# A change to a kernel

A Trainium2 kernel in raw Bass. Each change is traced through the code before it is run; then its result is given, and at the end why.

## The inputs

From the reference program:

~~~python
kernel_name = 'mk_audio_tower_d1_tok_audfeat256_r4_b8ccdb'
~~~

The reference program's inputs, by name, type and shape:

~~~text
x: float32 [128, 375, 64]
L0_tok_A_log: float32 [3, 64, 64]
L0_tok_D: float32 [3, 64]
L0_tok_W_dbc: float32 [3, 129, 64]
L0_tok_W_dt: float32 [3, 64, 1]
L0_tok_b_dt: float32 [3, 64]
L0_attn_Wqkv: float32 [192, 64]
L0_attn_bqkv: float32 [192]
L0_attn_Wproj: float32 [64, 64]
L0_attn_bproj: float32 [64]
L0_attn_temperature: float32 [1, 8, 1, 1]
L0_ffn_router_w1: float32 [64, 32]
L0_ffn_router_b1: float32 [32]
L0_ffn_router_w2: float32 [32, 6]
L0_ffn_router_b2: float32 [6]
L0_ffn_expert_w1: float32 [6, 64, 64]
L0_ffn_expert_b1: float32 [6, 64]
L0_ffn_expert_w2: float32 [6, 64, 64]
L0_ffn_expert_b2: float32 [6, 64]
L0_ffn_expert_w3: float32 [6, 64, 64]
L0_ffn_expert_b3: float32 [6, 64]
~~~

## The kernel

This version passes the check below. Parts that the changes do not touch are left out, as marked.

~~~python
from contextlib import ExitStack
from math import prod
import concourse.bass as bass
from concourse import mybir
ALU = mybir.AluOpType
ACT = mybir.ActivationFunctionType
F32 = mybir.dt.float32
BF16 = mybir.dt.bfloat16
I32 = mybir.dt.int32
AX_X = mybir.AxisListType.X
P = 128
UNDERFLOW = -87.5
CLAMP = 40.0
OVERFLOW = 2.0 ** 60
LN_EPS = 1e-5
NORM_EPS = 1e-12
LN2 = 0.6931471805599453
def audio_tower(nc, x, A_log, Dp, W_dbc, W_dt, b_dt, Wqkv, bqkv, Wproj, bproj, temperature,
                r_w1, r_b1, r_w2, r_b2, e_w1, e_b1, e_w2, e_b2, e_w3, e_b3, out):
    NBATCH, _, E = x.shape
    LAYERS, _, NS = A_log.shape
    H = temperature.shape[1]
    HD = E // H
    NX, _, HID = e_w1.shape
    RH = r_w1.shape[1]
    TOUT = out.shape[1]
    T = [TOUT << (LAYERS - 1 - l) for l in range(LAYERS)]
    GB = 8
    NPAIR = GB // 2
    NG = NBATCH // GB
    COLS = 4 * TOUT
    UNITS = {"A": 0, "B": 0, "C": 1, "D": 2}
    NBANK = {"A": 2, "B": 2, "C": 2, "D": 1}
    WIDE = {"A": COLS, "B": COLS, "C": COLS, "D": COLS // 2}
    FLAG = {"A": 0, "B": 1, "C": 2, "D": 3}
    XJ = 3
    XP = T[0] // XJ
    NEP = NX // 2
# ... lines 39 to 41 left out
    with ctx:
        LINE, GRAIN = 64, 32
        laid = [0]
        def sb(name, shape, dt=F32):
            laid[0] += -(-prod(shape[1:]) * {F32: 4, BF16: 2, I32: 4}[dt] // GRAIN) * GRAIN
            return ctx.enter_context(nc.sbuf_tensor(name, shape, dt))
        def lined(name, shape, dt=F32):
            if laid[0] % LINE:
                sb(f"{name}_gap", [P, GRAIN // 4])
            return sb(name, shape, dt)
        sems = {}
        def sem(name):
            if name not in sems:
                sems[name] = ctx.enter_context(nc.semaphore(name))
            return sems[name]
        ring = ctx.enter_context(nc.psum_tensor("ring", [P, 8, 512], F32))
# ... lines 58 to 97 left out
        least = sb("least", [P, 4])
        decay = lined("decay", [P, LAYERS, NS])
        decay_max = sb("decay_max", [P, LAYERS])
        nbdt_col = sb("nbdt_col", [P, LAYERS])
# ... lines 102 to 122 left out
        GROWS = 9 * NX
# ... lines 124 to 126 left out
        def per_unit(name, extra=0):
            return {u: sb(f"{name}_{u}", [P, NBANK[u] * COLS + extra]) for u in UNITS}
        xin = {u: lined(f"xin_{u}", [XP, 2, XJ, 2, E]) for u in "AB"}
        xs = {u: lined(f"x_{u}", [P, 3, -(-WIDE[u] // 16) * 16])[:, :, 0:WIDE[u]] for u in UNITS}
        soft = per_unit("soft")
        quad = per_unit("quad", 1)
# ... lines 133 to 138 left out
        seen = sb("seen", [P, 4, NG])
        rows = {u: sb(f"rows_{u}", [P, WIDE[u] // 2]) for u in UNITS}
        rows_hi, rows_three = ({u: sb(f"rows_{n}_{u}", [P, WIDE[u] // 2], BF16) for u in UNITS}
                                         for n in ("hi", "three"))
        rows_left = {u: sb(f"rows_left_{u}", [P, WIDE[u] // 2]) for u in UNITS}
        gen_w = sb("gen_w", [P, 2, P])
        gen_a = sb("gen_a", [P, 1])
        h_in = [sb(f"h_in{i}", [P, COLS]) for i in range(2)]
        h_mid = [sb(f"h_mid{i}", [P, COLS]) for i in range(2)]
        KROW = 96
        HEAD = HD + 1
# ... lines 150 to 156 left out
        q_exp = sb("q_exp", [P, NPAIR, 4, TOUT])
        v1 = sb("v1", [KROW + 1, NPAIR, 2 * H, 32])
        pm = [[sb(f"pm{b}{h}", [KROW + 1, 2, 4, TOUT]) for h in range(2)] for b in range(2)]
        yT = sb("yT", [P, NPAIR, 2 * TOUT])
        y_rec = lined("y_rec", [P, 2 * TOUT])
        attT = lined("attT", [P, NPAIR, 2, TOUT])
        rh = sb("rh", [P, COLS])
        oh0 = sb("oh0", [TOUT, GB, NX])
        oh1 = sb("oh1", [TOUT, GB, NX])
        st = sb("st", [TOUT, 8, GB])
        logit, prob, rest, key, ties, both = (sb(n, [TOUT, GB, NX]) for n in ("logit", "prob", "rest", "key", "ties", "both"))
        tie_sum = sb("tie_sum", [TOUT, 1])
        gate = sb("gate", [TOUT, GB, NX])
        gate_rest = sb("gate_rest", [TOUT, GB, NX])
        gate_part = sb("gate_part", [TOUT, GB, E], BF16)
        gateT = sb("gateT", [P, COLS], BF16)
        fin = lined("fin", [P, COLS])
        hid1 = sb("hid1", [P, 2, COLS])
        hid2 = sb("hid2", [P, 2, COLS])
        hidw = [lined(f"hidw{k}", [P, 2, COLS]) for k in range(NEP)]
        WE = LAYERS * 2 * E
        w_bc = hidw[0][:].rearrange("p b c -> p (b c)")[:, 0:WE].rearrange("p (l k e) -> p l k e", l=LAYERS, k=2)
        w_c0 = hidw[1][0:NS, 0, 0:LAYERS * E].rearrange("p (l e) -> p l e", l=LAYERS)
        cols_in = hidw[2][0:4 * LAYERS, 0, 0:P]
        wqkv_in, wv_in = (fin[0:r, P * i:P * i + P].rearrange("p (k e) -> p k e", k=2) for i, r in enumerate((P, E)))
        wp_in = y_rec[0:E, 0:P].rearrange("p (j c) -> p j c", j=4)
        b3, b3_one, b3_left = (attT[:, i].rearrange("p a n -> p (a n)")[:, 0:E] for i in range(3))
        b3_mask_in = attT[:, 3].rearrange("p a n -> p (a n)")[:, 0:16]
        b3_in = attT[0:NX, 0].rearrange("p a n -> p (a n)")[:, E:2 * E]
        b3_to = attT[0:NX, 3].rearrange("p a n -> p (a n)")[:, 16:16 + P]
        osb = lined("osb", [TOUT, GB, E])
        flag_f = sb("flag_f", [1, 1])
        flag_sum = sb("flag_sum", [P, 1])
        flag_i = sb("flag_i", [1, 1], I32)
        ORDER = {
            "pe": ("prep.w0:0/0 A.xT:0/2 prep.w1:0/1 A.row:0/0 B.xT:0/2 B.row:0/2 prep.qkvp:0/0 A.z:0/2 B.dpre:0/4 B.z:0/6 "
                    "A.dpre:0/2 prep.w2:0/0 B.s:0/2 B.b:0/6 B.xT:1/0 A.s:0/4 B.c:0/2 B.row:1/0 A.b:0/4 B.dpre:1/6 A.xT:1/0 "
                    "B.z:1/6 A.c:0/2 B.b:1/0 prep.cen:0/4 A.row:1/5 C.row:0/0 B.s:1/6 A.z:1/0 B.c:1/4 C.dpre:0/4 C.z:0/2 "
                    "A.dpre:1/4 B.xT:2/0 C.b:0/6 C.s:0/2 B.row:2/0 A.b:1/4 C.c:0/0 A.s:1/6 B.dpre:2/2 A.xT:2/0 A.c:1/2 B.z:2/6 "
                    "D.row:0/0 A.row:2/1 B.b:2/4 B.s:2/6 D.dpre:0/2 B.xT:3/2 B.c:2/0 D.z:0/6 C.row:1/3 A.z:2/4 A.dpre:2/2 D.b:0/0 "
                    "D.s:0/6 C.dpre:1/2 C.z:1/4! A.s:2/6! B.row:3/4! C.s:1/2 C.b:1/0! D.c:0/4! B.dpre:3/6 A.xT:3/4! C.c:1/0! "
                    "A.b:2/4! A.row:3/6 att.cen:0/1! att.var:0/3 A.c:2/0! B.b:3/2! att.rs:0/4! B.z:3/6! D.row:1/0 att.qk:0/4 "
                    "D.dpre:1/4 B.s:3/6 C.row:2/0 att.n2:0/1 A.dpre:3/2 B.c:3/0! D.z:1/6! A.z:3/4! C.dpre:2/0! att.nq:0/2 "
                    "C.z:2/6! D.b:1/4! D.s:1/0! B.xT:4/2! C.b:2/2! B.row:4/4! D.c:1/0! att.v:0/5! A.s:3/6! att.s0:0/0,4 "
                    "B.dpre:4/4! C.c:2/2! A.xT:4/0! C.s:2/4! att.cen:1/6! att.y0:0/2! att.s2:0/0,6! A.b:3/2! att.var:1/4! "
                    "att.s1:0/6,4! att.y2:0/0 D.row:2/1 A.c:3/2! att.rs:1/6! att.y1:0/4 B.b:4/2! B.z:4/0! D.dpre:2/4 att.qk:1/6 "
                    "att.s3:0/4,0! C.row:3/7 B.c:4/2! B.s:4/0! A.row:4/5! D.z:2/3! att.n2:1/6 att.y3:0/7! C.dpre:3/2 D.s:2/4 "
                    "D.b:2/6! att.v:1/1! att.nrow:0/0! att.nq:1/2 B.xT:5/4! att.nb0:0/6 att.nb1:0/0! C.z:3/2! A.dpre:4/4! "
                    "C.b:3/6! B.row:5/0! att.proj:0/1 att.s0:1/4,2 C.s:3/0! ffn.cen:0/4! D.c:2/6! att.y0:1/2 A.z:4/4! "
                    "att.s2:1/2,6! C.c:3/0! A.s:4/4 att.cen:2/6! B.dpre:5/0! ffn.var:0/2! att.var:2/3 A.xT:5/6! A.b:4/0! "
                    "ffn.rs:0/2 att.rs:2/4 D.row:3/6! att.y2:1/7! B.z:5/2! ffn.rh:0/6! A.row:5/5! A.c:4/6! D.dpre:3/4! B.b:5/0! "
                    "att.qk:2/2! att.s1:1/6,4! B.s:5/2! ffn.h1_0:0/6! att.n2:2/0! ffn.lg:0/1! D.z:3/4! C.row:4/0! att.y1:1/2! "
                    "att.s3:1/4,6! ffn.h2_0:0/2! att.nq:2/6! C.dpre:4/0 C.z:4/4! att.y3:1/6! D.b:3/0! B.c:5/4! att.v:2/7! "
                    "B.xT:6/2! D.s:3/4! att.nrow:1/6 ffn.gT:0/7! C.b:4/0! A.dpre:5/2! B.row:6/7! ffn.h1_1:0/4! A.z:5/2! "
                    "att.nb0:1/6! att.s0:2/0,4! att.nb1:1/6! ffn.g_0:0/2! C.s:4/0! D.c:3/6! ffn.h2_1:0/4! ffn.h1_2:0/2! "
                    "att.proj:1/7! A.s:5/4! B.dpre:6/2! ffn.cen:1/6 A.xT:6/0! C.c:4/2! att.cen:3/6! A.b:5/4! ffn.g_1:0/6! "
                    "ffn.var:1/2! att.var:3/3! att.y0:2/1! A.row:6/0 ffn.h2_2:0/6! att.s2:2/0,2! att.rs:3/4! ffn.rs:1/6 A.c:5/2! "
                    "att.qk:3/4 ffn.g_2:0/0! ffn.rh:1/6 att.y2:2/3! att.s1:2/4,0! B.b:6/2! D.row:4/6! ffn.lg:1/7 B.z:6/0! "
                    "D.z:4/4! att.y1:2/7! D.dpre:4/0! C.row:5/6 att.n2:3/4! ffn.h1_0:1/0! att.s3:2/4,2! ffn.o:0/6! C.dpre:5/4 "
                    "D.s:4/2! B.s:6/0! att.y3:2/6! ffn.h2_0:1/4! C.z:5/6! att.nq:3/2! B.c:6/0! att.nrow:2/4! B.xT:7/6! "
                    "att.nb1:2/2 att.nb0:2/4 A.dpre:6/0! D.b:4/2! C.b:5/6! ffn.oT:0/4! ffn.gT:1/5! ffn.h1_1:1/0! att.v:3/5! "
                    "B.row:7/3! ffn.g_0:1/0! att.proj:2/4! att.s0:3/6,2! D.c:4/0! C.s:5/4! ffn.h2_1:1/0! B.dpre:7/6! A.z:6/2! "
                    "ffn.cen:2/0! C.c:5/4! att.cen:4/6! ffn.g_1:1/2! A.s:6/0! ffn.h1_2:1/4! A.b:6/2! ffn.var:2/7! att.y0:3/6! "
                    "att.var:4/7! A.xT:7/4! att.s2:3/6,0! att.rs:4/4! ffn.rs:2/2! A.c:6/6! att.qk:4/4 B.b:7/2! att.y2:3/0 "
                    "A.row:7/1! att.s1:3/4,6! B.z:7/0! ffn.h2_2:1/4! ffn.rh:2/2! ffn.g_2:1/6! C.row:6/0! att.n2:4/1 D.row:5/2! "
                    "att.y1:3/3! ffn.lg:2/5! att.s3:3/2,6! D.dpre:5/0 ffn.o:1/4 att.y3:3/3 B.c:7/0! ffn.h1_0:2/6! C.z:6/4! "
                    "A.dpre:7/2! B.s:7/0! D.z:5/6! ffn.h2_0:2/4! att.nq:4/2! att.nrow:3/7! C.dpre:6/4! D.b:5/0! ffn.oT:1/6! "
                    "att.v:4/7! att.nb1:3/4! att.nb0:3/2! D.s:5/0! ffn.gT:2/6! B.xT:8/4! ffn.g_0:2/6 ffn.h1_1:2/2! C.b:6/0! "
                    "att.s0:4/4,6! B.row:8/2! att.proj:3/3! A.z:7/6! D.c:5/0! C.c:6/4! ffn.cen:3/2 ffn.h2_1:2/0! C.s:6/2! "
# ... lines 226 to 229 left out
                    "att.y2:4/4! att.y3:4/5! att.v:5/4! B.c:8/2! ffn.h2_0:3/0 D.s:6/6! ffn.h1_1:3/4! att.nq:5/2! ffn.gT:3/0 "
                    "att.nrow:4/1! A.dpre:8/4! ffn.g_0:3/6 C.s:7/2! ffn.oT:2/1! att.nb0:4/6! att.nb1:4/4! B.xT:9/0! C.b:7/6! "
                    "att.proj:4/4 B.row:9/3! ffn.h2_1:3/0! att.s0:5/2,4! D.c:6/0! A.z:8/6! ffn.h1_2:3/0! ffn.g_1:3/2! B.dpre:9/4! "
                    "A.s:8/6 ffn.cen:4/0! att.cen:6/2 A.b:8/4! A.xT:9/0! att.var:6/2 C.c:7/6! A.row:9/3 ffn.var:4/0! att.y0:5/1! "
                    "att.s2:5/6,2! att.rs:6/0 ffn.h2_2:3/4! ffn.rs:4/6! att.qk:6/0 A.c:8/2! ffn.rh:4/6 B.z:9/4! B.b:9/6! "
                    "D.row:7/2! att.y2:5/3! att.s1:5/4,0! att.n2:6/2! ffn.lg:4/3! ffn.g_2:3/0! D.dpre:7/6! att.y1:5/4 C.row:8/5 "
                    "att.s3:5/0,6! ffn.o:3/4! A.dpre:9/2 D.z:7/6! B.s:9/0! ffn.h1_0:4/4! att.y3:5/3! ffn.oT:3/2! C.dpre:8/4! "
                    "D.s:7/6 D.b:7/0! att.nrow:5/3 att.v:6/2! ffn.gT:4/3! att.nq:6/4! C.z:8/6! ffn.h2_0:4/2! B.c:9/4! "
                    "ffn.h1_1:4/0! att.nb0:5/6! att.nb1:5/2! C.b:8/4! B.xT:10/6! att.s0:6/0,2! B.row:10/6 att.proj:5/7! "
# ... lines 239 to 242 left out
                    "att.s3:6/6,0! ffn.h1_0:5/4! ffn.o:4/3! D.dpre:8/6 att.nq:7/1 att.y3:6/3! A.dpre:10/4! D.s:8/6! C.dpre:9/0! "
                    "C.z:9/2! B.s:10/4! att.nrow:6/0! ffn.h2_0:5/2! D.b:8/6! att.nb1:6/0 B.xT:11/2! ffn.gT:5/5! ffn.oT:4/4! "
                    "C.b:9/0! att.nb0:6/2! B.row:11/4! att.v:7/7! D.c:8/2! ffn.h1_1:5/4! ffn.g_0:5/6! att.proj:6/0! B.c:10/2! "
                    "att.s0:7/4,6! A.z:10/2! ffn.cen:6/0 C.s:9/6! att.cen:8/4 B.dpre:11/2! A.s:10/0! ffn.h2_1:5/4! C.c:9/2! "
# ... lines 247 to 250 left out
                    "ffn.gT:6/7 ffn.h2_0:6/2! D.b:9/0! D.s:9/6! att.nrow:7/4! A.dpre:11/2! ffn.h1_1:6/4! att.nb0:7/6 att.nb1:7/0! "
                    "B.xT:12/2! D.c:9/0! C.b:10/4! C.z:10/6! A.z:11/0! ffn.oT:5/3! att.v:8/2! B.row:12/6! att.proj:7/7! "
                    "att.s0:8/4,2! ffn.g_0:6/0! C.s:10/6! ffn.cen:7/4! att.cen:9/0! ffn.h2_1:6/2! ffn.h1_2:6/4! A.s:11/0! "
                    "B.dpre:12/2! att.y0:8/6! A.xT:12/4! C.c:10/6! att.s2:8/2,0! A.b:11/4! att.var:9/6! ffn.var:7/7! ffn.g_1:6/2! "
# ... lines 255 to 257 left out
                    "att.y3:8/2! att.v:9/3! D.b:10/0! ffn.h2_0:7/6! att.nq:9/4 ffn.gT:7/3! att.nrow:8/2 A.dpre:12/0! B.c:12/6! "
                    "B.xT:13/2! ffn.g_0:7/4! ffn.h1_1:7/0! C.b:11/6! ffn.oT:6/2! att.nb1:8/4! att.nb0:8/0! D.c:10/2! "
                    "ffn.h2_1:7/4! A.z:12/0! att.proj:8/2! B.row:13/3! att.s0:9/6,4! C.c:11/2! A.s:12/0 att.cen:10/4! "
                    "ffn.cen:8/2! C.s:11/6! B.dpre:13/4 A.xT:13/2! ffn.h1_2:7/0! ffn.g_1:7/4! A.row:13/2 ffn.var:8/3! A.b:12/6! "
                    "att.y0:9/0! att.var:10/1! ffn.h2_2:7/4! att.s2:9/2,0! att.rs:10/4! ffn.rs:8/6! A.c:12/0! att.qk:10/4 "
                    "ffn.g_2:7/6! B.b:13/0! ffn.rh:8/2! att.s1:9/6,4! ffn.lg:8/2 att.n2:10/3 B.z:13/6! D.row:11/0! att.y1:9/2! "
                    "C.row:12/4 att.s3:9/6,0! att.y2:9/2! B.s:13/4! D.dpre:11/6! ffn.o:7/3! att.y3:9/2 D.z:11/6! C.dpre:12/4 "
                    "D.b:11/0! ffn.h1_0:8/2! att.nq:10/6! att.nrow:9/4! ffn.oT:7/5! ffn.gT:8/1 D.s:11/2! ffn.h2_0:8/6! "
                    "att.nb0:9/4 att.nb1:9/0! A.dpre:13/2! B.c:13/6! C.z:12/4! ffn.h1_1:8/0! C.b:12/6! B.xT:14/2! att.v:10/5! "
                    "att.proj:9/4! ffn.g_0:8/2! B.row:14/0! A.z:13/6! ffn.h2_1:8/4! D.c:11/0! C.s:12/2! ffn.cen:9/6! "
# ... lines 268 to 271 left out
                    "D.dpre:12/4! att.nq:11/6 att.y3:10/2! B.c:14/0! C.dpre:13/4! C.z:13/6! att.nrow:10/3 D.z:12/0! B.s:14/4! "
                    "A.dpre:14/6! att.nb0:10/2 ffn.oT:8/0! ffn.gT:9/1 att.nb1:10/6! D.s:12/2! D.b:12/0! ffn.h2_0:9/4! att.v:11/7! "
                    "ffn.g_0:9/4! B.xT:15/0! C.b:13/2! ffn.h1_1:9/6! D.c:12/4! B.row:15/1 att.proj:10/0! ffn.h2_1:9/6 A.z:14/4! "
                    "C.c:13/2! att.s0:11/0,6! C.s:13/4! ffn.cen:10/2! ffn.h1_2:9/6! A.s:14/0! att.cen:12/2 B.dpre:15/4! "
# ... lines 276 to 279 left out
                    "C.z:14/4! att.nq:12/0 att.nrow:11/6 D.b:13/2! D.s:13/4! ffn.h2_0:10/6! att.v:12/1! att.nb0:11/4! C.b:14/6! "
                    "A.dpre:15/2! att.nb1:11/0! ffn.oT:9/5! ffn.h1_1:10/2! D.c:13/0! att.proj:11/4 ffn.gT:10/5! A.z:15/6! "
                    "ffn.cen:11/4 ffn.g_0:10/2 C.s:14/0! C.c:14/6! ffn.h2_1:10/4! ffn.h1_2:10/2! att.s0:12/6,4! ffn.g_1:10/2! "
                    "A.s:15/0! att.cen:13/6! att.y0:12/5 att.s2:12/6,2! A.b:15/4! D.row:14/1! att.var:13/0! ffn.var:11/6! "
# ... lines 284 to 286 left out
                    "D.c:14/2! C.z:15/0! att.nrow:12/6 att.v:13/7! att.nb1:12/2 att.nb0:12/0 ffn.h1_1:11/4! ffn.gT:11/2! "
                    "att.proj:12/3 att.s0:13/6,0 ffn.g_0:11/2! C.s:15/4! ffn.cen:12/0! ffn.oT:10/2! att.cen:14/6! C.b:15/0! "
                    "att.y0:13/3 att.var:14/4! ffn.var:12/5! ffn.h2_1:11/6! ffn.h1_2:11/4! ffn.rs:12/2 att.rs:14/6! ffn.g_1:11/0! "
                    "ffn.rh:12/2 C.c:15/4! ffn.h2_2:11/6! att.s2:13/2,0! ffn.g_2:11/4! att.qk:14/6! ffn.lg:12/3! att.s1:13/4,0! "
# ... lines 291 to 462 left out
            "pool": ("prep.masks0:0 prep.pads1:0 prep.masks1:0 A.three:0 B.three:0 prep.pads0:0 prep.pads2:0 B.du:0 A.du:0 "
# ... lines 464 to 487 left out
                    "att.qe:14 D.y:15 ffn.first:13 att.qe:15 ffn.split:13 ffn.first:14 ffn.split:14 ffn.first:15 ffn.split:15"),
            "sp": ("B.load:0 A.load:0 prep.l0:0 A.swap:0 B.swap:0 B.load:1 A.load:1 prep.l1:0 prep.l4:0 B.swap:1 B.load:2 "
                    "A.swap:1 A.load:2 C.swap:0 B.load:3 B.swap:2 D.swap:0 A.swap:2 C.swap:1 A.load:3 B.swap:3 B.load:4 A.swap:3 "
                    "D.swap:1 C.swap:2 A.load:4 B.swap:4 B.load:5 D.swap:2 C.swap:3 A.load:5 A.swap:4 B.load:6 B.swap:5 D.swap:3 "
                    "A.load:6 A.swap:5 C.swap:4 B.load:7 B.swap:6 D.swap:4 C.swap:5 A.load:7 A.swap:6 ffn.store:0 B.swap:7 "
                    "A.load:8 D.swap:5 C.swap:6 B.load:8 A.swap:7 B.load:9 B.swap:8 ffn.store:1 D.swap:6 C.swap:7 A.swap:8 "
                    "A.load:9 B.load:10 B.swap:9 ffn.store:2 D.swap:7 A.load:10 A.swap:9 C.swap:8 ffn.store:3 B.swap:10 D.swap:8 "
                    "B.load:11 A.swap:10 C.swap:9 A.load:11 ffn.store:4 B.swap:11 D.swap:9 A.swap:11 B.load:12 C.swap:10 "
                    "A.load:12 B.load:13 B.swap:12 A.load:13 ffn.store:5 A.swap:12 C.swap:11 D.swap:10 B.swap:13 B.load:14 "
                    "A.load:14 D.swap:11 A.swap:13 ffn.store:6 C.swap:12 B.swap:14 B.load:15 A.swap:14 D.swap:12 A.load:15 "
                    "C.swap:13 ffn.store:7 B.swap:15 A.swap:15 D.swap:13 C.swap:14 ffn.store:8 D.swap:14 ffn.store:9 C.swap:15 "
                    "D.swap:15 ffn.store:10 ffn.store:11 ffn.store:12 ffn.store:13 ffn.store:14 ffn.store:15"),
        }
        SPARE = dict([
# ... lines 502 to 507 left out
            *((job, 6) for job in "ffn.g_2 att.nb0 att.var B.c C.s B.xT ffn.h1_0 A.b B.z D.z ffn.h1_1 D.b ffn.gT A.xT ffn.g_1 att.y2 D.s".split()),
            *((job, 7) for job in "ffn.oT".split()),
        ])
        JOBS = {f"{u}.{j}": (2, f"dve {u}.{r}") for u in UNITS
                for j, r in (("z", "quad"), ("b", "scan"), ("s", "based"), ("c", "carry"))}
        JOBS |= {f"{u}.dpre": (2, f"act {u}.exp") for u in UNITS} | {f"{u}.xT": (2, f"act {u}.x") for u in "AB"}
        JOBS |= {f"{u}.gen": (4, f"dve {u}.carry") for u in UNITS}
        JOBS |= {f"{u}.row": (1, f"act {u}.row") for u in UNITS}
        JOBS |= {f"{w}.{j}": (n, r) for w in ("att", "ffn")
                 for j, n, r in (("cen", 2, f"act {w}.sq"), ("var", 1, f"act {w}.lnv"), ("rs", 2, f"dve {w}.hn"))}
        JOBS |= {"att.qk": (2, "act att.qkb"), "att.n2": (1, "act att.rqk"), "att.nq": (2, "dve att.hat"), "att.v": (1, "act att.v1"),
                 "att.nrow": (1, "act att.nln"), "att.proj": (1, "dve att.mid"),
                 "ffn.rh": (2, "act ffn.rh"), "ffn.lg": (1, "dve ffn.route1"), "ffn.gT": (1, "act ffn.gateT"),
                 "ffn.o": (1, "dve ffn.fin"), "ffn.oT": (1, "act ffn.out")}
        JOBS |= {f"att.s{q}{h}": (2, f"act att.pm{q}{h}") for q in range(4) for h in range(2)}
        PAIRED = {f"att.s{q}": (f"att.s{q}0", f"att.s{q}1") for q in range(4)}
# ... lines 524 to 528 left out
        PARTS = {"dve ffn.route1": ["mx", "shift"],
                 "dve ffn.top": ["sum", "rest", "rsum", "m1", "diff", "oh1"],
                 "pool ffn.split": ["w1", "w", "gate", "hi", "mid", "rest", "lo", "both", "ties"]}
        PARTS |= {f"pool {u}.three": ["left", "mid", "three"] for u in UNITS}
        SSM_STEPS = ["sp swap", "pe row", "act row", "dve most", "pool three", "pe dpre", "act exp", "act ln", "dve delta", "pool du", "act decay",
                     "pe z", "dve quad", "pe b", "dve vin", "dve scan", "pe s", "dve base", "dve based",
                     "pe c", "pe gen", "act gen", "dve carry", "pool y"]
        NORM_STEPS = ["pe cen", "act sq", "pe var", "act lnv", "act rstd", "pe rs", "dve hn"]
        ATT_STEPS = NORM_STEPS + ["pe qk", "act qkb", "act qksq", "pe n2", "act rqk", "act lnorm",
# ... lines 538 to 541 left out
        FFN_STEPS = NORM_STEPS + ["pe rh", "act rh", "pe lg", "dve route1", "pool first", "act prexp", "dve top",
                                  "act topexp", "act topln", "act toprec", "pool split", "pe gT", "act gateT"]
        for k_ in range(NEP):
            FFN_STEPS += [f"pe h1_{k_}", f"act hid1_{k_}", f"pe h2_{k_}", f"act hid2_{k_}", f"pe g_{k_}", f"dve hidw{k_}"]
        FFN_STEPS += ["pe o", "dve fin", "pe oT", "act out", "sp store"]
        IN_ORDER = []
        for u_, steps_ in (("A", ["sp load", "pe xT", "act x"] + SSM_STEPS + ["pool pooled"]),
                           ("B", ["sp load", "pe xT", "act x"] + SSM_STEPS + ["pool pooled"]),
                           ("C", SSM_STEPS + ["pool pooled"]), ("D", SSM_STEPS),
                           ("att", ATT_STEPS), ("ffn", FFN_STEPS)):
            IN_ORDER += [(w_.split()[0], f"{u_}.{w_.split()[1]}") for w_ in steps_]
        def entries(text):
            return [(w, int(g)) for w, g in (entry.split("/")[0].split(":") for entry in text.split())]
        FIRST = {tuple(entry.split("/")[0].split(":")) for entry in ORDER["pe"].split() if entry[-1] == "!"}
        MAIN = {who: entries(ORDER[who]) for who in ORDER}
        for who, steps_ in MAIN.items():
            assert len(set(steps_)) == len(steps_)
        JOBS["prep.flag"] = (1, "dve prep.again")
        JOBS["prep.most"] = (1, "dve prep.mostof")
        JOBS["prep.ends"] = (1, "dve prep.ends")
        for k_ in range(LAYERS):
            JOBS[f"prep.w{k_}"] = (1, f"dve prep.w{k_}")
        JOBS["prep.qkvp"] = (1, "dve prep.qkvp")
        JOBS["prep.cen"] = (1, "dve prep.cen")
        GENERAL = {who: [(w, g) for g in range(NG, 2 * NG) for e, w in IN_ORDER if e == who] for who in ORDER}
        COUNT = {}
        for who_ in ("pe", "act", "dve", "pool"):
            n_ = 0
            for w_, g_ in MAIN[who_] + GENERAL[who_]:
                if w_[2:] == "gen" or (who_ == "act" and w_[:4] == "prep" and w_ not in ("prep.exp", "prep.ends")):
                    continue
                for part in PARTS.get(f"{who_} {w_}", [w_.split(".")[1]]):
                    n_ += 1
                    COUNT[f"{who_} {w_.split('.')[0]}.{part}", g_] = n_
                COUNT[f"{who_} {w_}", g_] = n_
        for g_ in range(2 * NG):
            COUNT["sp A.load", g_] = COUNT["sp B.load", g_] = 64 * (g_ + 1)
            COUNT["sp ffn.store", g_] = 16 * (g_ + 1)
            for u_ in UNITS:
                COUNT[f"sp {u_}.swap", g_] = 32 * (g_ + 1)
        done = {who: sem(f"{who.replace(' ', '_').replace('.', '_')}_done") for who in
                ("pe", "act", "dve", "pool", "sp A.load", "sp B.load", *(f"sp {u}.swap" for u in UNITS), "sp ffn.store")}
        BANK = {(w, g): b for w, b in SPARE.items() for g in range(NG, 2 * NG)}
        for entry in ORDER["pe"].split():
            step_, banks_ = entry.split("/")
            w_, g_ = step_.split(":")
            BANK |= {(job, int(g_)): int(b) for job, b in zip(PAIRED.get(w_, (w_,)), banks_.rstrip("!").split(","))}
        BEFORE = {}
        in_bank = {}
        for step_, g_ in MAIN["pe"] + GENERAL["pe"]:
            for w_ in PAIRED.get(step_, (step_,)):
                here = range(BANK[w_, g_], BANK[w_, g_] + JOBS[w_][0])
                BEFORE[w_, g_] = {in_bank[b] for b in here if b in in_bank}
                in_bank.update({b: (w_, g_) for b in here})
        def waiter(eng):
            seen = {}
            def need(g, *steps, back=0):
                at = {}
                for w in steps:
                    if g >= back:
                        who = w if w[:2] == "sp" else w.split()[0]
                        at[who] = max(at.get(who, 0), COUNT[w, g - back])
                for who, count in at.items():
                    if seen.get(who, 0) < count:
                        eng.wait_ge(done[who], count)
                        seen[who] = count
            return need
        def out_of(job, g):
            return ring[:, BANK[job, g]:BANK[job, g] + JOBS[job][0]]
        def walk(steps, do, late):
            ready = False
            for w, g in steps:
                u, s = w.split(".")
                if not ready and u in ("att", "ffn"):
                    late()
                    ready = True
                do(g, u, s)
        def delta_made(u, g):
            return f"act {u}.ln" if g < NG else f"dve {u}.delta"
        def x_ready(u):
            return {"C": ("pool A.pooled", "pool B.pooled"), "D": ("pool C.pooled",)}.get(u, (f"act {u}.x",))
        def x_read(u):
            return (f"pe {u}.row", f"pe {u}.z", f"dve {u}.quad", f"dve {u}.based", f"pool {u}.du", f"sp {u}.swap")
        def halves(ap):
            return ap.rearrange("p (b c) -> p b c", b=2)
        def qk_made(i, g):
            return out_of("att.qk", g)[:, :, i * COLS // 2:(i + 1) * COLS // 2]
        def b_made(u, g):
            return out_of(f"{u}.b", g).rearrange("p b c -> p (b c)")[:, 512 - WIDE[u]:512 + WIDE[u]]
        def logits_made(g):
            return out_of("ffn.lg", g)[0:TOUT, 0, 0:GB * NX].rearrange("m (b e) -> m b e", e=NX)
        def columns(ap, u):
            return ap.rearrange("p (q t) -> p q t", t=T[UNITS[u]])[:, :, 1:]
        NFIRST, NSSM, NQKVP, NLATE, MASKS = 7, 2, 4, 31, 37
        prep = {n: sem(f"prep_{n}") for n in
# ... lines 637 to 639 left out
        def _(sp):
            n = {"first": 0, "qkvp": 0, "late": 0}
            def load(dst, src, of):
                sp.dma_start(dst, src, allow_slow_non_contiguous=True).then_inc(prep[of], 16)
                n[of] += 1
            def load_x(u, first, which=range(4)):
                for b in which:
                    sp.dma_start(xin[u][:, b // 2, :, (b % 2) ^ (b // 2), :],
                                 x[bass.ds(first + (0 if u == "A" else 4) + b, 1), 0:T[0], :].rearrange(
                                     "b (p j) e -> p (b j) e", j=XJ)).then_inc(done[f"sp {u}.load"], 16)
            load_x("A", 0, (2, 3))
            load(w_bc[:, :, 0, :], W_dbc[:, 1:1 + 2 * NS, :].rearrange("l r e -> r l e"), "first")
# ... lines 652 to 660 left out
            def prepare(s):
                for k in range(2):
                    half = slice(E * k, E * k + E)
                    if s == "l0":
                        for i in range(2):
                            load(rw2[E * k:E * k + RH, i, k ^ i, :], r_w2, "late")
                        load(rb1_col[E * k:E * k + RH, :], r_b1.rearrange("(e a) -> e a", a=1), "late")
                    if s == "l1":
                        if k == 0:
                            load(b3_in, e_b3, "late")
                    if s == "l4":
                        for b in range(2):
                            load(w2[half, :, b, :], e_w2.rearrange("(c k) h f -> k h c f", k=2)[k ^ b], "late")
                        load(w3[half, :, :], e_w3.rearrange("(c k) h o -> k h c o", k=2)[k], "late")
                if s == "l0":
                    load(rw1[:, 0:RH], r_w1[None].broadcast_to([2, E, RH]), "late")
                    load(rw2[RH:RH + 1].rearrange("r i k e -> r (i k) e"),
                         r_b2.rearrange("(a c e) -> a c e", a=1, c=1).broadcast_to([1, 4, NX]), "late")
            need = waiter(sp)
            def do(g, u, s):
                if u == "prep":
                    prepare(s)
                if s == "load" and g > 0:
                    need(g, f"pe {u}.xT", back=1)
                    load_x(u, g % NG * GB)
                if s == "swap":
                    need(g, *x_ready(u))
                    need(g, f"pe {u}.z", f"pool {u}.du", f"dve {u}.based", back=1)
                    for r in (0, E):
                        sp.dma_start(xs[u][E - r:2 * E - r, 2, :], xs[u][r:r + E, 1, :]).then_inc(done[f"sp {u}.swap"], 16)
                if s == "store":
                    need(g, "act ffn.out")
                    n_out = GB // 2 if g == NG - 1 else GB
                    sp.dma_start(out[bass.ds(g % NG * GB, n_out), :, :].rearrange("b t e -> t b e"),
                                 osb[:, 0:n_out]).then_inc(done["sp ffn.store"], 16)
            walk(MAIN["sp"], do, lambda: None)
            assert n == {"first": 4, "qkvp": 2, "late": NLATE - 16}
            sp.wait_ge(prep["flag"], 1)
            again = sp.value_load(flag_i[0:1, 0:1], min_val=0, max_val=1)
            with sp.If(again != 0):
                sp.wait_ge(done["sp ffn.store"], 16 * NG)
                sp.wait_ge(sem("last_store"), 16)
                walk(GENERAL["sp"], do, lambda: None)
                sp.wait_ge(done["sp ffn.store"], 32 * NG)
            sp.wait_ge(done["sp ffn.store"], 16 * NG)
            sp.wait_ge(sem("last_store"), 16)
        @block.gpsimd
        def _(pool):
            g = nc.gpsimd
            cst = sem("masks")
            g.memset(ident[:], 0.0).then_inc(sem("ident"), 1)
            pool.wait_ge(sem("ident"), 1)
            g.affine_select(out=ident[:], in_=ident[:], compare_op=ALU.not_equal, fill=1.0, base=0,
                            pattern=[[-1, P]], channel_multiplier=1).then_inc(sem("ident"), 1)
            pool.wait_ge(sem("ident"), 2)
            need, me = waiter(pool), done["pool"]
            def prepare(g_, u, s):
                pads = sem(s)
                if s == "masks0":
                    g.memset(sel[:], 0.0).then_inc(cst, 1)
                    g.memset(blk_head[:], 1.0).then_inc(cst, 1)
                    g.memset(head16[:], 1.0).then_inc(cst, 1)
                    g.memset(norm_rows[:], 0.0).then_inc(cst, 1)
                    pool.wait_ge(cst, 4)
                    sv = sel[:].rearrange("r b (x m) -> r (b x) m", x=2)
                    for i in range(6):
                        g.affine_select(out=sv, in_=sv, compare_op=ALU.not_equal, fill=1.0, base=-(E * (i // 3) + 3 * NX * (i % 3)),
                                        pattern=[[-1, NX], [0, HID]], channel_multiplier=1).then_inc(cst, 1)
                        pool.wait_ge(cst, 5 + i)
                    g.affine_select(out=norm_rows[:], in_=norm_rows[:], compare_op=ALU.not_equal, fill=1.0, base=0,
                                    pattern=[[0, 4], [-32, 4], [-HEAD, 2]], channel_multiplier=1).then_inc(cst, 1)
                    g.tensor_copy(ident_bf[:], ident[0:TOUT, 0:TOUT]).then_inc(cst, 1)
                    for off, mult in ((0, 1), (HD - 1, -1)):
                        for t_, c in ((blk_head, HD), (head16, 1)):
                            v = t_[:].rearrange("p (a c) -> p a c", c=c)
# ... lines 736 to 782 left out
            def ssm(g_, u, s):
# ... lines 784 to 792 left out
                if s == "du":
                    need(g_, delta_made(u, g_), f"sp {u}.swap")
                    need(g_, f"dve {u}.vin", f"dve {u}.base", back=1)
                    g.tensor_tensor(halves(du[u][:]), halves(delta[u][:]), xs[u][:, 0::2, :], ALU.mult).then_inc(me, 1)
                if s == "y" and u == "D":
                    need(g_, "dve D.carry", "dve D.based")
                    need(g_, "dve att.mid", back=len(h_in))
                    g.tensor_tensor(h_in[g_ % len(h_in)][:], base[u][:], carry[u][:], ALU.add).then_inc(me, 1)
                elif s == "y":
                    need(g_, f"dve {u}.carry", f"dve {u}.based")
# ... lines 803 to 813 left out
            def attention(g_, u, s):
                if s == "qe":
                    need(g_, "dve att.hat")
                    need(g_, *(f"pe att.s{q}" for q in range(4)), back=1)
                    wide = [P, NPAIR, 4, TOUT]
                    g.tensor_tensor(q_exp[:],
                                    qk[:, 0, :].rearrange("p (q t) -> p q t", q=NPAIR)[:, :, None, :].broadcast_to(wide),
                                    mask_q[:, None, :, None].broadcast_to(wide), ALU.mult).then_inc(me, 1)
            def experts(g_, u, s):
# ... lines 823 to 829 left out
                if s == "split":
                    wide = [TOUT, GB, 3, NX]
                    need(g_, "act ffn.topexp", "dve ffn.oh1")
                    g.tensor_tensor(gate[:], oh1[:], st[:, 6, :, None].broadcast_to([TOUT, GB, NX]), ALU.mult).then_inc(me, 1)
                    need(g_, "pool ffn.w1", "pool ffn.first")
                    g.tensor_tensor(gate_rest[:], oh0[:], gate[:], ALU.add).then_inc(me, 1)
                    need(g_, "pool ffn.w", "act ffn.toprec")
                    g.tensor_tensor(gate[:], gate_rest[:], st[:, 3, :, None].broadcast_to([TOUT, GB, NX]), ALU.mult).then_inc(me, 1)
                    need(g_, "pool ffn.gate")
                    need(g_, "pe ffn.gT", back=1)
# ... lines 840 to 850 left out
            def do(g_, u, s):
                {"att": attention, "ffn": experts, "prep": prepare}.get(u, ssm)(g_, u, s)
# ... lines 853 to 858 left out
        def _(act):
# ... lines 860 to 875 left out
            for dst, src, r in ((wqkv_in, Wqkv[0:P, :], P), (wv_in, Wqkv[P:P + E, :], E)):
                act.dma_start(dst, src[:, None, :].broadcast_to([r, 2, E]), allow_slow_non_contiguous=True).then_inc(prep["qkvp"], 16)
            need, me = waiter(act), done["act"]
            def ssm(g, u, s):
                l = UNITS[u]
# ... lines 881 to 980 left out
            def experts(g, u, s):
# ... lines 982 to 994 left out
                if s == "topln":
                    need(g, "act ffn.topexp")
                    need(g, "act ffn.toprec", back=1)
                    a.activation(st[:, 2, :], st[:, 6, :], ACT.Ln, bias=1.0).then_inc(me, 1)
                if s == "toprec":
                    need(g, "act ffn.topln")
                    need(g, "pool ffn.gate", back=1)
                    a.activation(st[:, 3, :], st[:, 2, :], ACT.Exp, scale=-1.0).then_inc(me, 1)
                if s[:4] == "hid1":
                    k = int(s[5])
                    need(g, f"pe ffn.h1_{k}")
                    need(g, f"pe ffn.h2_{(k - 1) % NEP}", back=0 if k else 1)
                    for h in range(2):
                        ins = a.activation(hid1[:, h], out_of(f"ffn.h1_{k}", g)[:, h, 0:COLS], ACT.Relu,
                                           bias=b1_col[:, h, k:k + 1])
                    ins.then_inc(me, 1)
                if s[:4] == "hid2":
                    k = int(s[5])
                    need(g, f"pe ffn.h2_{k}")
                    need(g, f"dve ffn.hidw{(k - 1) % NEP}", back=0 if k else 1)
                    a.activation(hid2[:], out_of(f"ffn.h2_{k}", g)[:, :, 0:COLS], ACT.Relu, bias=b2_col[:, k:k + 1]).then_inc(me, 1)
                if s == "gateT":
                    need(g, "pe ffn.gT")
                    need(g, *(f"pe ffn.g_{k}" for k in range(NEP)), "pe ffn.o", back=1)
                    wide = TOUT + TOUT % 2
                    a.activation(gateT[:].rearrange("r (q n) -> r q n", q=NPAIR),
                                 out_of("ffn.gT", g)[:, 0, :].bitcast(BF16)[:, 0:NPAIR * wide].rearrange(
                                     "r (q n) -> r q n", q=NPAIR)[:, :, 0:TOUT], ACT.Copy).then_inc(me, 1)
                if s == "out":
                    need(g, "pe ffn.oT")
                    need(g, "sp ffn.store", back=1)
                    if g == NG:
                        act.wait_ge(sem("last_store"), 16)
                    a.activation(osb[:].rearrange("t b e -> t (b e)"), out_of("ffn.oT", g)[0:TOUT, 0, :],
                                 ACT.Copy).then_inc(me, 1)
                    if g == NG - 1:
                        act.wait_ge(me, COUNT["act ffn.out", g])
                        act.dma_start(out[g * GB + GB // 2:(g + 1) * GB, :, :].rearrange("b t e -> t b e"),
                                      osb[:, GB // 2:GB]).then_inc(sem("last_store"), 16)
            def load(dst, src):
                act.dma_start(dst, src, allow_slow_non_contiguous=True).then_inc(prep["late"], 16)
            def prepare(g, u, s):
                if s == "ends":
                    q = sem("ends_exp")
                    need(g, "dve prep.ends")
                    a.activation(least[:], least[:], ACT.Exp).then_inc(q, 1)
                    act.wait_ge(q, 1)
                    a.activation(least[:], least[:], ACT.Ln, bias=1.0).then_inc(me, 1)
                if s == "exp":
                    act.wait_ge(prep["ssm"], 16 * NSSM)
                    a.activation(decay[:], decay[:], ACT.Exp).then_inc(me, 1)
                if s == "l2":
                    for k in range(2):
                        load(bqk_col[E * k:E * k + E, :], bqkv[0:P].rearrange("(c e) -> e c", c=2))
                    load(bv_nat[:], bqkv[P:P + E].rearrange("(a e) -> a e", a=1).broadcast_to([P, E]))
                    load(wp_nat[:], Wproj[None].broadcast_to([2, E, E]))
                    load(bp_col[:], bproj.rearrange("(e a) -> e a", a=1)[None].broadcast_to([2, E, 1]))
                    load(temp_row[:], temperature.rearrange("a (k h) b c -> (a b c) k h", k=1).broadcast_to([P, 2, H]))
                if s == "l3":
                    for k in range(2):
                        for i in range(2):
                            load(w1[E * k:E * k + E, (i ^ k)::2, :], e_w1.rearrange("(c i) d h -> i d c h", i=2)[i])
                if s == "l5":
                    for k in range(2):
                        half = slice(E * k, E * k + E)
                        for j in range(2):
                            load(b1_col[half, j, :], e_b1.rearrange("(c k) h -> k h c", k=2)[k ^ j])
                        load(b2_col[half, :], e_b2.rearrange("(c k) h -> k h c", k=2)[k])
            def do(g, u, s):
                {"att": attention, "ffn": experts, "prep": prepare}.get(u, ssm)(g, u, s)
            def late():
                need(0, "dve prep.late")
# ... lines 1067 to 1072 left out
        def _(pe):
            mm = nc.tensor.matmul
            pe.wait_ge(sem("ident"), 2)
            pe.wait_ge(prep["const"], 13)
            need, me = waiter(pe), done["pe"]
            def bank(g, job):
                for earlier, g_e in BEFORE[job, g]:
                    need(g_e, *JOBS[earlier][1:])
                return out_of(job, g)
            def prepare(g, u, s):
                o = bank(g, f"prep.{s}")[:, 0]
                if s == "most":
                    need(g, "dve prep.most")
                    nc.tensor.transpose(o[0:4, 0:P], most[:], ident[:]).then_inc(me, 1)
                if s == "ends":
                    need(g, "dve prep.mostof")
                    mm(o[:, 0:8], ones_row[:], most_at[:].rearrange("p k u -> p (k u)"), start=True, stop=True).then_inc(me, 1)
                if s == "flag":
                    need(g, "dve prep.flags")
                    mm(o[0:1, 0:1], flag_sum[:], blk_mean[:, 0:1], start=True, stop=False, skip_group_check=True)
                    mm(o[0:1, 0:1], flag_sum[:], blk_mean[:, E:E + 1], start=False, stop=True,
                       skip_group_check=True).then_inc(me, 1)
                if s[0] == "w":
                    l, two = int(s[1]), "r k e -> r (k e)"
                    pe.wait_ge(prep["first"], 16 * NFIRST)
                    mm(o[:, 0:P], w_bc[0:NS, l].rearrange(two), w_c0[:, l, None, :].broadcast_to([NS, 2, E]), start=True, stop=True)
                    if l == 0:
                        mm(o[:, 3 * P:3 * P + 4 * LAYERS], cols_in, ident[0:4 * LAYERS, 0:4 * LAYERS], start=True, stop=True)
                    nc.tensor.transpose(o[:, 2 * P:3 * P], w_bc[:, l].rearrange(two), ident[:]).then_inc(me, 1)
                if s == "cen":
                    need(g, "dve prep.late")
                    pe.wait_ge(prep["late"], 16 * NLATE)
                    mm(o[:, 0:NX * HID], blk_cen[:], w1[:].rearrange("p c h -> p (c h)"), start=True, stop=True)
                    mm(o[:, NX * HID:NX * HID + E], blk_cen[:], rw1[:], start=True, stop=True)
                    mm(o[:, NX * HID + E:NX * HID + 2 * E], b3_to, b3_in, start=True, stop=True).then_inc(me, 1)
                if s == "qkvp":
                    need(g, "dve prep.mean")
                    nc.tensor.transpose(o[:, 0:P], wqkv_in[:].rearrange("r k e -> r (k e)"), ident[:])
                    nc.tensor.transpose(o[:, P:P + E], wv_in[:].rearrange("r k e -> r (k e)"), ident[0:E, 0:E])
                    ins = nc.tensor.transpose(o[:, P + E:P + 2 * E], wp_in[:].rearrange("r j d -> r (j d)"), ident[0:E, 0:E])
                    ins.then_inc(me, 1)
            def ssm(g, u, s):
                l, wide = UNITS[u], WIDE[u]
                if s != "xT":
                    need(0, f"dve prep.w{l}")
# ... lines 1118 to 1361 left out
            def do(g, u, s):
                if (f"{u}.{s}", str(g)) in FIRST:
                    for job in PAIRED.get(f"{u}.{s}", (f"{u}.{s}",)):
                        bank(g, job)
                {"att": attention, "ffn": experts, "prep": prepare}.get(u, ssm)(g, u, s)
            def late():
                need(0, "dve prep.cen")
# ... lines 1369 to 1374 left out
        def _(dve):
# ... lines 1376 to 1414 left out
            dve.wait_ge(made, consts)
            need, me = waiter(dve), done["dve"]
            def prepare(g, u, s):
                c = sem(f"made_{s}")
# ... lines 1419 to 1464 left out
                if s == "flags":
# ... lines 1466 to 1476 left out
                    dve.wait_ge(c, 8)
                    ts(tie_sum[:], tie_sum[:], 2.0 * GB * NG + 0.5, None, ALU.is_gt).then_inc(c, 1)
                    dve.wait_ge(c, 9)
                    tt(flag_sum[0:TOUT], flag_sum[0:TOUT], tie_sum[:], ALU.add).then_inc(c, 1)
# ... lines 1481 to 1573 left out
            def ssm(g, u, s):
                l, wide = UNITS[u], WIDE[u]
                W = 2 * wide
                def made_by(job):
                    need(g, f"pe {u}.{job}")
                    return out_of(f"{u}.{job}", g)[:, :, 0:wide]
# ... lines 1580 to 1634 left out
            def norm(g, u, s):
                w = u[0]
                if s == "hn":
                    need(g, f"pe {u}.rs")
                    need(g, *(("pe att.qk", "pe att.v") if u == "att" else
                              ("pe ffn.rh", "pe ffn.h1_0", "pe ffn.h1_1", "pe ffn.h1_2")), back=1)
                    by = out_of(f"{u}.rs", g)[:, :, 0:COLS // 2]
                    if u == "att":
                        tt(nrm_a[:, :, 0:TOUT].rearrange("p (b q) t -> p b q t", b=2), by.rearrange("p b (q t) -> p b q t", t=TOUT),
                           h_in[g % len(h_in)][:].rearrange("p (b q t) -> p b q t", b=2, t=TOUT), ALU.mult).then_inc(me, 1)
                    else:
                        tt(halves(nrm_f[:]), by, halves(h_mid[g % len(h_mid)][:]), ALU.mult).then_inc(me, 1)
            def attention(g, u, s):
                norm(g, u, s)
# ... lines 1649 to 1666 left out
            def spread(col):
                return col[:, :, None].broadcast_to([TOUT, GB, NX])
            def chosen(g, to, name, made_key):
                q, n_q = sem(f"ties_{name}"), 3 * (g - NG)
                made_key.then_inc(q, 1)
                dve.wait_ge(q, n_q + 1)
                v.tensor_reduce(st[:, 0], key[:], AX_X, ALU.max).then_inc(q, 1)
                dve.wait_ge(q, n_q + 2)
                tt(to[:], key[:], spread(st[:, 0]), ALU.is_equal).then_inc(q, 1)
            def experts(g, u, s):
                norm(g, u, s)
                def step(ins, name):
                    ins.then_inc(me, 1)
                    need(g, f"dve ffn.{name}")
# ... lines 1681 to 1718 left out
                if s == "fin":
                    need(g, "pe ffn.o")
                    need(g, "pe ffn.oT", back=1)
                    tt(fin[:], out_of("ffn.o", g)[:, 0, 0:COLS], h_mid[g % len(h_mid)][:], ALU.add).then_inc(me, 1)
            def do(g, u, s):
                {"att": attention, "ffn": experts, "prep": prepare}.get(u, ssm)(g, u, s)
# ... lines 1725 to 1729 left out
_INS = ["x", "L0_tok_A_log", "L0_tok_D", "L0_tok_W_dbc", "L0_tok_W_dt", "L0_tok_b_dt", "L0_attn_Wqkv",
# ... lines 1731 to 1733 left out
_OUTS = [((128, 93, 64), "float32")]
def kernel(**inputs):
# ... lines 1736 to 1741 left out
    for name in _INS:
        a = _np.ascontiguousarray(inputs[name])
        arrays[f"in_{name}_dram"] = a
        args.append(nc.dram_tensor(f"in_{name}_dram", a.shape, _mybir.dt.from_np(a.dtype), kind="ExternalInput").ap())
    for i, (shape, dtype) in enumerate(_OUTS):
        dt = _mybir.dt.from_np(_np.dtype(dtype))
        args.append(nc.dram_tensor(f"out_{i}_dram", shape, dt, kind="ExternalOutput").ap())
# ... lines 1749 to 1753 left out
~~~

## The check

Each version is built for the chip and then run in the instruction-level simulator with its race detector on. The run must end, and the outputs must be finite and agree with the reference within bounds. A version can fail by a data race, a semaphore race, a deadlock, NaN or inf, wrong values, a read of memory that it has not written, or a refusal by the build. The simulator fills memory that was never written with NaN and refuses most reads of bytes that still belong to an earlier tile. The race detector takes semaphore waits and drains, with what follows from them, as order. Queue order serves between TensorE's matmuls and transposes, except in the row-tile case below; on another engine it does not order a compute instruction's write after an earlier compute instruction's read, whatever the distance. It also counts as data races, when nothing orders them, two engines on one PSUM bank and 32-partition quadrant, reads included; two matmuls from different row tiles of one tiling mode into one bank and quadrant; and two Pool instructions in which different Q7 cores both read or both write the same 16 partitions, the cores being counted from each operand's start partition. A wait on an engine's compute instruction covers its earlier compute instructions. Most reads of SBUF or PSUM bytes last written under another tensor's name are refused, padding included.

## Change 1, to the kernel above

~~~diff
--- before.py
+++ after.py
@@ -184,7 +184,7 @@
         b3_mask_in = attT[:, 3].rearrange("p a n -> p (a n)")[:, 0:16]
         b3_in = attT[0:NX, 0].rearrange("p a n -> p (a n)")[:, E:2 * E]
         b3_to = attT[0:NX, 3].rearrange("p a n -> p (a n)")[:, 16:16 + P]
-        osb = lined("osb", [TOUT, GB, E])
+        osb = [lined(f"osb{i}", [TOUT, GB, E]) for i in range(2)]
         flag_f = sb("flag_f", [1, 1])
         flag_sum = sb("flag_sum", [P, 1])
         flag_i = sb("flag_i", [1, 1], I32)
@@ -576,11 +576,11 @@
                 COUNT[f"{who_} {w_}", g_] = n_
         for g_ in range(2 * NG):
             COUNT["sp A.load", g_] = COUNT["sp B.load", g_] = 64 * (g_ + 1)
-            COUNT["sp ffn.store", g_] = 16 * (g_ + 1)
+            COUNT[f"sp ffn.store{g_ % len(osb)}", g_] = 16 * (g_ // len(osb) + 1)
             for u_ in UNITS:
                 COUNT[f"sp {u_}.swap", g_] = 32 * (g_ + 1)
         done = {who: sem(f"{who.replace(' ', '_').replace('.', '_')}_done") for who in
-                ("pe", "act", "dve", "pool", "sp A.load", "sp B.load", *(f"sp {u}.swap" for u in UNITS), "sp ffn.store")}
+                ("pe", "act", "dve", "pool", "sp A.load", "sp B.load", *(f"sp {u}.swap" for u in UNITS), *(f"sp ffn.store{i}" for i in range(len(osb))))}
         BANK = {(w, g): b for w, b in SPARE.items() for g in range(NG, 2 * NG)}
         for entry in ORDER["pe"].split():
             step_, banks_ = entry.split("/")
@@ -692,17 +692,20 @@
                     need(g, "act ffn.out")
                     n_out = GB // 2 if g == NG - 1 else GB
                     sp.dma_start(out[bass.ds(g % NG * GB, n_out), :, :].rearrange("b t e -> t b e"),
-                                 osb[:, 0:n_out]).then_inc(done["sp ffn.store"], 16)
+                                 osb[g % len(osb)][:, 0:n_out]).then_inc(done[f"sp ffn.store{g % len(osb)}"], 16)
             walk(MAIN["sp"], do, lambda: None)
             assert n == {"first": 4, "qkvp": 2, "late": NLATE - 16}
             sp.wait_ge(prep["flag"], 1)
             again = sp.value_load(flag_i[0:1, 0:1], min_val=0, max_val=1)
             with sp.If(again != 0):
-                sp.wait_ge(done["sp ffn.store"], 16 * NG)
+                for i in range(len(osb)):
+                    sp.wait_ge(done[f"sp ffn.store{i}"], 16 * NG // len(osb))
                 sp.wait_ge(sem("last_store"), 16)
                 walk(GENERAL["sp"], do, lambda: None)
-                sp.wait_ge(done["sp ffn.store"], 32 * NG)
-            sp.wait_ge(done["sp ffn.store"], 16 * NG)
+                for i in range(len(osb)):
+                    sp.wait_ge(done[f"sp ffn.store{i}"], 32 * NG // len(osb))
+            for i in range(len(osb)):
+                sp.wait_ge(done[f"sp ffn.store{i}"], 16 * NG // len(osb))
             sp.wait_ge(sem("last_store"), 16)
         @block.gpsimd
         def _(pool):
@@ -1022,15 +1025,15 @@
                                      "r (q n) -> r q n", q=NPAIR)[:, :, 0:TOUT], ACT.Copy).then_inc(me, 1)
                 if s == "out":
                     need(g, "pe ffn.oT")
-                    need(g, "sp ffn.store", back=1)
+                    need(g, f"sp ffn.store{g % len(osb)}", back=len(osb))
                     if g == NG:
                         act.wait_ge(sem("last_store"), 16)
-                    a.activation(osb[:].rearrange("t b e -> t (b e)"), out_of("ffn.oT", g)[0:TOUT, 0, :],
+                    a.activation(osb[g % len(osb)][:].rearrange("t b e -> t (b e)"), out_of("ffn.oT", g)[0:TOUT, 0, :],
                                  ACT.Copy).then_inc(me, 1)
                     if g == NG - 1:
                         act.wait_ge(me, COUNT["act ffn.out", g])
                         act.dma_start(out[g * GB + GB // 2:(g + 1) * GB, :, :].rearrange("b t e -> t b e"),
-                                      osb[:, GB // 2:GB]).then_inc(sem("last_store"), 16)
+                                      osb[g % len(osb)][:, GB // 2:GB]).then_inc(sem("last_store"), 16)
             def load(dst, src):
                 act.dma_start(dst, src, allow_slow_non_contiguous=True).then_inc(prep["late"], 16)
             def prepare(g, u, s):
~~~

### Trace

1. Hunks in order.
 - `osb` becomes a list of two `[TOUT, GB, E]` SBUF tensors, `osb0` and `osb1`.
 - `COUNT` for stores is keyed `sp ffn.store0` or `sp ffn.store1`, with value 16 * (g_ // 2 + 1).
 - `done` gets two store semaphores in place of one.
 - The sp store reads `osb[g % 2]` and increments the semaphore of its parity. The waits around `sp.If` become loops over both, with 16 * NG // 2 and 32 * NG // 2.
 - Act `out` waits on its parity with `back=2`, writes `osb[g % 2]`, and its half store at g == NG - 1 reads `osb[g % 2]`.

2. Shapes. `_OUTS` gives (128, 93, 64), so TOUT = 93, NBATCH = 128, NG = 16, E = 64. Each `osb` takes 8 * 64 * 4 = 2048 bytes per partition. `lined` starts `osb0` on a multiple of 64, and 2048 is a multiple of 64, so `osb1` needs no gap and the later tensors shift by exactly 2048 bytes. The printed tensors after it (`flag_f`, `flag_sum`, `flag_i`) are unlined. The total cannot be formed, since lines 58 to 97, 133 to 138 and 150 to 156 are left out. The aliasing of `w_bc` onto `hidw` and of `wqkv_in` onto `fin` shows that space was economised, so a small risk stays. The growth is 2 KiB against the roughly 208 KiB the Trainium skill's SBUF page names as usable.

3. Are the names defined before use? `osb` is assigned before the `COUNT` loop and before `done`. In `need`, `who = w if w[:2] == "sp"` gives `sp ffn.store0`, which is a key of `done`. For g = 2, `COUNT["sp ffn.store0", 0]` = 16. For g = 3, `COUNT["sp ffn.store1", 1]` = 16. The parity of g and g - 2 is equal, so the key exists for every g from 2 to 31. The sp order still spells the step `ffn.store:g`, which `entries` and `walk` split to s = "store", and no printed `need` asks for the old name. One more semaphore is added; the total is not shown, but the increase is one.

4. Count values by hand. Even g = 0, 2, 14 give 16, 32, 16 * 8 = 128. Odd g = 1, 3, 15 give 16, 32, 128. The main walk issues eight stores per parity, each adding 16, so the final wait 16 * 16 // 2 = 128 is met exactly. The general walk adds eight more each, reaching 256 = 32 * 16 // 2. No wait exceeds what is produced.

5. Does act overwrite a buffer still being read? For g = 0 and g = 1, `g >= back` is false and there is no wait. They write `osb0` and `osb1`, which nobody has read. For g = 2, act waits store0 >= 16, and only store 0 has incremented it. The full 16 means the data has moved, as the Trainium skill's DMA page states. For g = 8 the wait is store0 >= 16 * 4 = 64, for stores 0, 2, 4, 6. For g = 15 it is store1 >= 16 * 7 = 112, for stores 1 to 13. All close on `need(g, f"sp ffn.store{g % len(osb)}", back=len(osb))`.

6. Can different increments meet one wait? Two stores may now be in flight, of g and g + 1, but on different semaphores. Store g + 2 is issued after `need(g, "act ffn.out")`, and act `out` of g + 2 is issued only after store g reached its full count. So two stores of one parity never overlap, and the warning about two DMAs sharing a semaphore does not apply.

7. Does sp read `osb` after it is written? `need(g, "act ffn.out")` waits for the activation of the same g. Each count is strictly later than the last, and where `seen` suppresses it, sp has already waited for at least that act count. The store reads `osb[g % 2]`, the buffer written in the same g under the same name. The activation covers 93 partitions and all 512 columns, so no NaN padding is read.

8. Last group, g = 15. Act writes `osb1`, waits on its own count, then stores columns 4:8 to `out[124:128]` into `last_store`. Sp stores 0:4 to `out[120:124]`. Both are reads of `osb1`, and the DRAM ranges are disjoint. The wait on `me` covers the activation's completion before the DMA is issued.

9. General path. At g = 16 act waits store0 >= `COUNT[..., 14]` = 128 and `last_store` >= 16, then writes `osb0`. At g = 17 it writes `osb1`: store1 >= `COUNT[..., 15]` = 128 covers sp's half, and the `last_store` wait at g = 16, earlier on the same queue, covers act's half. Is the DRAM output rewritten while an old store is landing? Sp waits 128 on both semaphores and `last_store` before `walk(GENERAL["sp"], ...)`, so that is ordered.

10. The old wait on store g - 1 is gone from act. What else did it order? It implied that sp had issued store g - 1, and so had passed the waits of the earlier entries of its list and that store's own wait on act's output of g - 1, which is on act itself. In PSUM, `ffn.oT` is read after `need(g, "pe ffn.oT")`, and a later writer of that bank waits `act ffn.out` through `JOBS` and `BEFORE`. That path does not depend on the store. Sp's swap and load completions have their own semaphores. The act lines that write `xs` are left out (ssm), so their waits are not judged.

11. Deadlock? Act now waits on an older store than before, so the wait graph only loses edges. Store g - 2 precedes store g in sp's list and needs only act output g - 2. No cycle arises.

12. Operand legality. The activation still reads fp32 PSUM and writes fp32 SBUF, and `osb[g % 2][:]` rearranges as before. The DMA source `osb[...][:, 0:n_out]` is the same AP form. The loop variable `i` in the sp body overwrites nothing used later.

13. Weighing. No fault follows from the printed lines. The riskiest access is the act write to `osb1` at g = 17, after two DMAs from different queues read it. It is closed by the parity wait of 128 plus the `last_store` wait at g = 16. What remains is the unseen SBUF total for 2 KiB, and any left-out use of the old semaphore name. The forecast is that the version passes.

Verdict before the run: it passes the check (chance of passing: 90 in 100).

### Result

The version passed the check. It also gave the right result on a Trainium2 chip.

## Why change 1 passed

A near version failed with a semaphore race:

~~~text
SemaphoreRace: Activation (I-4364) waits for semaphore $110 sp_ffn_store_done >= 16, which can be met by SP (I-248) (incremented it to 16) and also by SP (I-281) (incremented it to 32): on hardware the wait may pass after either.
~~~

From that version to this one:

~~~diff
--- before.py
+++ after.py
@@ -577,9 +577,9 @@
         for g_ in range(2 * NG):
             COUNT["sp A.load", g_] = COUNT["sp B.load", g_] = 64 * (g_ + 1)
-            COUNT["sp ffn.store", g_] = 16 * (g_ + 1)
+            COUNT[f"sp ffn.store{g_ % len(osb)}", g_] = 16 * (g_ // len(osb) + 1)
             for u_ in UNITS:
                 COUNT[f"sp {u_}.swap", g_] = 32 * (g_ + 1)
         done = {who: sem(f"{who.replace(' ', '_').replace('.', '_')}_done") for who in
-                ("pe", "act", "dve", "pool", "sp A.load", "sp B.load", *(f"sp {u}.swap" for u in UNITS), "sp ffn.store")}
+                ("pe", "act", "dve", "pool", "sp A.load", "sp B.load", *(f"sp {u}.swap" for u in UNITS), *(f"sp ffn.store{i}" for i in range(len(osb))))}
         BANK = {(w, g): b for w, b in SPARE.items() for g in range(NG, 2 * NG)}
         for entry in ORDER["pe"].split():
@@ -693,5 +693,5 @@
                     n_out = GB // 2 if g == NG - 1 else GB
                     sp.dma_start(out[bass.ds(g % NG * GB, n_out), :, :].rearrange("b t e -> t b e"),
-                                 osb[g % len(osb)][:, 0:n_out]).then_inc(done["sp ffn.store"], 16)
+                                 osb[g % len(osb)][:, 0:n_out]).then_inc(done[f"sp ffn.store{g % len(osb)}"], 16)
             walk(MAIN["sp"], do, lambda: None)
             assert n == {"first": 4, "qkvp": 2, "late": NLATE - 16}
@@ -699,9 +699,12 @@
             again = sp.value_load(flag_i[0:1, 0:1], min_val=0, max_val=1)
             with sp.If(again != 0):
-                sp.wait_ge(done["sp ffn.store"], 16 * NG)
+                for i in range(len(osb)):
+                    sp.wait_ge(done[f"sp ffn.store{i}"], 16 * NG // len(osb))
                 sp.wait_ge(sem("last_store"), 16)
                 walk(GENERAL["sp"], do, lambda: None)
-                sp.wait_ge(done["sp ffn.store"], 32 * NG)
-            sp.wait_ge(done["sp ffn.store"], 16 * NG)
+                for i in range(len(osb)):
+                    sp.wait_ge(done[f"sp ffn.store{i}"], 32 * NG // len(osb))
+            for i in range(len(osb)):
+                sp.wait_ge(done[f"sp ffn.store{i}"], 16 * NG // len(osb))
             sp.wait_ge(sem("last_store"), 16)
         @block.gpsimd
@@ -1023,5 +1026,5 @@
                 if s == "out":
                     need(g, "pe ffn.oT")
-                    need(g, "sp ffn.store", back=len(osb))
+                    need(g, f"sp ffn.store{g % len(osb)}", back=len(osb))
                     if g == NG:
                         act.wait_ge(sem("last_store"), 16)
~~~

Act's `out` step now lets two stores be in flight. Act writes `osb[0]` for g = 0 and `osb[1]` for g = 1 with no store wait, and sp issues each store after `need(g, "act ffn.out")`. At g = 2 act must know that store 0 has finished reading `osb[0]`.

The near version kept one semaphore, so its wait was `sp_ffn_store_done >= 16`. The message says SP (I-248), which took it to 16, and SP (I-281), which took it to 32, can each meet that wait. These are likely stores 0 and 1.

The DMA page gives the rule: a DMA runs on up to 16 engines that finish independently, and on the sp queue the sequencer at once adds the increments of the engines it does not use, so two DMAs in flight on one semaphore can fill each other's count.

Here each parity has its own semaphore: `then_inc(done[f"sp ffn.store{g % len(osb)}"], 16)`, met by `need(g, f"sp ffn.store{g % len(osb)}", back=len(osb))`. At g = 2 only store 0 can have raised store0. Store 2 needs act's output of g = 2, which comes after that wait, so same-parity stores never overlap. `COUNT` agrees: 16 for g = 0 and 1, and 128 for g = 14 and 15.

The trace in hindsight. The forecast was right. Step 6 decided it, with step 5's counts: separate semaphores, and same-parity stores that never overlap. The near run confirms the hazard that step 6 ruled out.

Step 11 is false in one place: store g - 2 "needs only act output g - 2". Sp must also pass the earlier entries of its list, such as `B.swap` and `B.load` with their own waits, before issuing it. The absence of a cycle still holds, since the old wait on store g - 1 already lay behind store g - 2 in that list.

Step 13 ranked g = 17 as riskiest; the near run reports the wait for 16. The pass settles the space doubt of step 2 and the doubt about a leftover semaphore name. Steps 2 and 10 left unprinted lines open.

To carry over. When a DMA source buffer is doubled so that two stores can be in flight, check that each slot has its own completion semaphore, and that the next store on it cannot be issued before the previous one has completed.
